# A change to a kernel

A Trainium2 kernel in raw Bass. Each change is traced through the code before it is run; then its result is given, and at the end why.

## The inputs

The reference program's inputs, by name, type and shape:

~~~text
L0_attn_x: float32 [16, 256, 128]
L0_attn_W_in: float32 [384, 128]
L0_attn_W_out: float32 [128, 128]
L0_ffn_W1: float32 [8, 128, 512]
L0_ffn_b1: float32 [8, 512]
L0_ffn_W2: float32 [8, 512, 128]
L0_ffn_b2: float32 [8, 128]
L0_ffn_Wr: float32 [128, 8]
L0_ffn_br: float32 [8]
L1_attn_norm_w: float32 [128]
L1_attn_in_w: float32 [256, 128]
L1_attn_in_b: float32 [256]
L1_attn_gate_w: float32 [256, 128]
L1_attn_gate_b: float32 [256]
L1_attn_b_w: float32 [256, 256]
L1_attn_b_b: float32 [256]
L1_attn_c_w: float32 [256, 256]
L1_attn_c_b: float32 [256]
L1_attn_d_w: float32 [256, 256]
L1_attn_d_b: float32 [256]
L1_attn_out_w: float32 [128, 256]
L1_attn_out_b: float32 [128]
L1_attn_a_log: float32 [256]
L1_ffn_Wq: float32 [128, 2560]
L1_ffn_Wkv: float32 [128, 5120]
L1_ffn_Ws: float32 [128, 40]
L1_ffn_Wd: float32 [128, 40]
L1_ffn_Wo: float32 [64, 640]
L2_attn_wq: float32 [128, 64]
L2_attn_wk: float32 [128, 64]
L2_attn_wv: float32 [128, 64]
L2_attn_fcq_w: float32 [64, 1024]
L2_attn_fcq_b: float32 [1024]
L2_attn_fck_w: float32 [64, 1024]
L2_attn_fck_b: float32 [1024]
L2_attn_fcv_w: float32 [64, 1024]
L2_attn_fcv_b: float32 [1024]
L2_attn_fco_w: float32 [1024, 128]
L2_attn_fco_b: float32 [128]
L2_ffn_Wg: float32 [128, 8]
L2_ffn_W1: float32 [8, 128, 256]
L2_ffn_b1: float32 [8, 256]
L2_ffn_W2: float32 [8, 256, 128]
L2_ffn_b2: float32 [8, 128]
L3_attn_Wq: float32 [128, 128]
L3_attn_Wk: float32 [128, 128]
L3_attn_Wv: float32 [128, 128]
L3_attn_Wb: float32 [4, 128]
L3_attn_conv_q: float32 [128, 4]
L3_attn_conv_k: float32 [128, 4]
L3_attn_conv_v: float32 [128, 4]
L3_attn_fir_s: float32 [4, 32, 3]
L3_attn_fir_m: float32 [4, 32, 15]
L3_attn_fir_l: float32 [4, 32, 63]
L3_attn_gate_w: float32 [4, 5, 128]
L3_attn_gate_b: float32 [4, 5]
L3_attn_log_temp: float32 [4, 1]
L3_attn_eps_param: float32 [4, 1]
L3_attn_norm_w: float32 [32]
L3_attn_Wo: float32 [128, 128]
L3_ffn_Wg: float32 [128, 8]
L3_ffn_W_in: float32 [8, 128, 512]
L3_ffn_W_out: float32 [8, 256, 128]
~~~

## The kernel

This version passes the check below. Parts that the changes do not touch are left out, as marked.

~~~python
import numpy as np
import concourse.bass as bass
from concourse import mybir
from contextlib import ExitStack
F32 = mybir.dt.float32
ALU = mybir.AluOpType
ACT = mybir.ActivationFunctionType
AX = mybir.AxisListType
LAYERS = [0, 1, 2, 3]
P = 128
BATCH, SEQ = 16, 256
TOKENS = BATCH * SEQ
GW = 512
GROUPS = TOKENS // GW
BPG = GW // SEQ
TPG = GW // P
TILES = TOKENS // P
EXPERTS = 8
REGION_WORDS = (10300, 12200)
WORK_WORDS = 21800
GATE_RING = 4
EXP_AND_LN = "natural_log_exp_and_others"
class Waits:
    def __init__(self, eng):
        self.eng, self.seen = eng, {}
    def wait_ge(self, sem, n):
        if n > 0 and self.seen.get(sem.name, 0) < n:
            self.seen[sem.name] = n
            self.eng.wait_ge(sem, n)
class Arena:
    def __init__(self, tensor, words, at=0):
        self.tensor, self.words, self.at = tensor, words, at
# ... lines 33 to 37 left out
    def ring(self, count, n=GW):
        return [self.take(n) for _ in range(count)]
def mm(pe, out, lhsT, rhs, first=True, last=True):
    return pe.matmul(out, lhsT, rhs, start=first, stop=last, skip_group_check=True)
def event(slot, start, step, lag, count):
    n, rest = divmod(slot - start - lag, step)
# ... lines 44 to 50 left out
def cols(t, g):
    return t[:, g * GW:(g + 1) * GW]
class Shared:
    def __init__(self, nc, ctx, ins, out):
        self.nc, self.ctx, self.ins, self.out = nc, ctx, ins, out
        self.xT = self.sb("x_channels", [P, TOKENS])
        self.xn = self.sb("normed_channels", [P, TOKENS])
        c = self.sb("constants", [P, 2 * P + 16])
        self.const = c
        self.ident, self.mean_w = c[:, 0:P], c[:, P:2 * P]
# ... lines 61 to 63 left out
        self.work = self.sb("work", [P, WORK_WORDS])
        self.bank = [ctx.enter_context(nc.psum_tensor(f"bank{i}", [P, GW], F32)) for i in range(8)]
        self.sem = {}
# ... lines 67 to 72 left out
    def sb(self, name, shape):
        return self.ctx.enter_context(self.nc.sbuf_tensor(name, shape, F32))
# ... lines 75 to 90 left out
class Norm:
    def __init__(self, k, n, squares):
        self.k, self.n, self.sq = k, n, squares
        self.mean, self.var = k.bank[0:2], k.bank[2:4]
# ... lines 95 to 139 left out
                v.tensor_tensor(cols(k.xn, g), cols(k.xn, g), self.sq[g % 3], ALU.mult).then_inc(s["ln_done"], 1)
class Router:
    def __init__(self, k, n, nth, weights, bank, work, steps, label):
        self.k, self.n, self.nth, self.w, self.bank = k, n, nth, weights, bank
        self.width = TILES * EXPERTS
        self.logit, self.prob, self.tmp, self.first, self.second = work.ring(5, self.width)
        self.col = work.take(TILES)
        self.gates = work.take(self.width)
        self.steps = steps
        self.at = sum(steps[:nth])
        self.staging = work.ring(2)
        self.rows = k.nc.dram_tensor(f"gate_rows_{label}", (EXPERTS, TOKENS), F32).ap()
# ... lines 152 to 158 left out
    def scalar_exp(self, a, on):
        s = self.k.sem
        on.wait_ge(s["route"], self.at + 3)
        a.activation(self.prob, self.logit, ACT.Exp).then_inc(s["probs"], 1)
# ... lines 163 to 166 left out
    def vector_softmax(self, v, on, bias=None):
        s, at = self.k.sem, self.at
# ... lines 169 to 171 left out
            v.tensor_copy(self.logit, bank).then_inc(s["route"], 1)
# ... lines 173 to 176 left out
        v.tensor_reduce(self.col, by_expert(self.logit), AX.X, ALU.max).then_inc(s["route"], 1)
        yield
        on.wait_ge(s["route"], at + 2)
        v.tensor_tensor(by_expert(self.logit), by_expert(self.logit), self.per_tile(self.col), ALU.subtract).then_inc(s["route"], 1)
# ... lines 181 to 183 left out
        v.tensor_reduce(self.col, by_expert(self.prob), AX.X, ALU.add).then_inc(s["route"], 1)
# ... lines 185 to 188 left out
        v.tensor_tensor(by_expert(self.prob), by_expert(self.prob), self.per_tile(self.col), ALU.mult).then_inc(s["route"], 1)
        yield
    def vector_first(self, v, on, mask, score, at):
        s = self.k.sem
        on.wait_ge(s["route"], at)
        v.tensor_reduce(self.col, by_expert(score), AX.X, ALU.max).then_inc(s["route"], 1)
        yield
        on.wait_ge(s["route"], at + 1)
        v.tensor_tensor(by_expert(self.tmp), by_expert(score), self.per_tile(self.col), ALU.is_equal).then_inc(s["route"], 1)
        yield
        on.wait_ge(s["route"], at + 2)
        v.tensor_tensor(by_expert(self.tmp), by_expert(self.tmp), self.weight(), ALU.mult).then_inc(s["route"], 1)
        yield
        on.wait_ge(s["route"], at + 3)
        v.tensor_reduce(self.col, by_expert(self.tmp), AX.X, ALU.max).then_inc(s["route"], 1)
        yield
        on.wait_ge(s["route"], at + 4)
        v.tensor_tensor(by_expert(mask), by_expert(self.tmp), self.per_tile(self.col), ALU.is_equal).then_inc(s["route"], 1)
        yield
    def vector_normalise(self, v, on, at, floor=None):
        s = self.k.sem
        on.wait_ge(s["route"], at)
        v.tensor_reduce(self.col, by_expert(self.gates), AX.X, ALU.add).then_inc(s["route"], 1)
# ... lines 212 to 215 left out
            v.tensor_scalar(self.col, self.col, floor, None, ALU.max).then_inc(s["route"], 1)
        on.wait_ge(s["route"], at + 1)
        v.reciprocal(self.col, self.col).then_inc(s["route"], 1)
        yield
        on.wait_ge(s["route"], at + 2)
        v.tensor_tensor(by_expert(self.gates), by_expert(self.gates), self.per_tile(self.col), ALU.mult).then_inc(s["route"], 1)
        yield
    def tensor_rows(self, pe, on, turned):
        k, s = self.k, self.k.sem
        end = self.at + self.steps[self.nth]
        for g in range(GROUPS):
            on.wait_ge(s["route"], end - GROUPS)
            on.wait_ge(s["route"], end - GROUPS + g)
            for i in range(TPG):
                t = TPG * g + i
                last = pe.transpose(self.bank[0:EXPERTS, i * P:(i + 1) * P],
                                    self.gates[:, t * EXPERTS:(t + 1) * EXPERTS], k.ident)
            last.then_inc(turned, 1)
            yield
    def vector_rows(self, v, on, turned):
        s, end = self.k.sem, self.at + self.steps[self.nth]
        for g in range(GROUPS):
            on.wait_ge(turned, g + 1)
            on.wait_ge(s[f"rows_landed{g % 2}"], 16 * (GROUPS // 2 * self.nth + g // 2))
            v.tensor_copy(self.staging[g % 2][0:EXPERTS, :], self.bank[0:EXPERTS, :]).then_inc(s["route"], 1)
            yield
    def sync_rows(self, sp, on):
        s, end = self.k.sem, self.at + self.steps[self.nth]
        for g in range(GROUPS):
            on.wait_ge(s["route"], end - GROUPS + g + 1)
            sp.dma_start(cols(self.rows, g), self.staging[g % 2][0:EXPERTS, :]).then_inc(s[f"rows_landed{g % 2}"], 16)
    def wait_rows(self, on):
# ... lines 248 to 260 stand in the diff
        self.s = {what: k.sem[f"{label}_{what}"] for what in kinds}
        self.fetched0, self.rows0 = k.gates_fetched, k.rows_fetched
        k.gates_fetched += GROUPS * EXPERTS
        k.rows_fetched += GROUPS * (b2 is not None)
    def sync_fetch(self, sp, on, g, e):
        k, s, n = self.k, self.s, g * EXPERTS + e
        i = (self.fetched0 + n) % GATE_RING
        self.router.wait_rows(on)
        on.wait_ge(s["gated"], (n - GATE_RING + 1) * self.nf)
        src = cols(self.router.rows, g)[e:e + 1, :].broadcast_to([P, GW])
        sp.dma_start(self.gate[i], src).then_inc(k.sem[f"gate_landed{i}"], 16)
    def sync_rows(self, sp, on, g):
        k = self.k
        on.wait_ge(self.s["down"], (g - 1) * (self.units + 1))
        i = (self.rows0 + g) % 2
        sp.dma_start(self.rows[g % 2][0:EXPERTS, :], cols(self.router.rows, g)).then_inc(k.sem[f"gate_row_landed{i}"], 16)
    def sync(self, sp, on):
        for g in range(GROUPS):
            for e in range(EXPERTS):
                self.sync_fetch(sp, on, g, e)
            if self.b2 is not None:
                self.sync_rows(sp, on, g)
    def tensor_up(self, pe, on, g, u):
        s, n, e, f = self.s, g * self.units + u, u // self.nf, u % self.nf
        x = cols(self.k.xn, g)
        b = self.up[n % len(self.up)]
        on.wait_ge(s["act"], n - len(self.up) + 1)
        last = mm(pe, b[:, :], self.W1(e, f), x)
        if self.second is not None:
            last.then_inc(s["up"], 1)
            on.wait_ge(s["second"], n)
            last = mm(pe, self.second[:, :], self.W1(e, self.nf + f), x)
        last.then_inc(s["up"], 1)
    def ups(self):
        return 2 if self.second is not None else 1
    def scalar_act(self, a, on, g, u):
        s, n = self.s, g * self.units + u
        on.wait_ge(s["up"], n * self.ups() + 1)
        h = self.hidden[n % len(self.hidden)]
        self.wait_hidden(on, n)
        kw = {} if self.b1 is None else {"bias": self.b1[:, u:u + 1]}
        a.activation(h, self.up[n % len(self.up)][:, :], self.func, **kw).then_inc(s["act"], 1)
    def wait_hidden(self, on, n):
        m = n - len(self.hidden)
        if m >= 0:
            per = self.units + (self.b2 is not None)
            on.wait_ge(self.s["down"], m // self.units * per + m % self.units + 1)
    def vector_gate(self, v, on, g, u):
        s, n, e = self.s, g * self.units + u, u // self.nf
        h = self.hidden[n % len(self.hidden)]
        on.wait_ge(s["act"], n + 1)
        if self.second is not None:
            on.wait_ge(s["up"], 2 * n + 2)
            v.tensor_tensor(h, h, self.second[:, :], ALU.mult).then_inc(s["second"], 1)
            return
        self.wait_gate(on, g, e)
        v.tensor_tensor(h, h, self.gate[(self.fetched0 + g * EXPERTS + e) % GATE_RING], ALU.mult).then_inc(s["gated"], 1)
# ... lines 318 to 326 left out
    def tensor_down(self, pe, on, g, u):
        s, n = self.s, g * self.units + u
        acc = self.acc[g % len(self.acc)]
# ... lines 330 to 332 left out
        end = u == self.units - 1
        mm(pe, acc[:, :], self.W2(u // self.nf, u % self.nf), self.hidden[n % len(self.hidden)],
           first=u == 0, last=end and self.b2 is None).then_inc(s["down"], 1)
# ... lines 336 to 341 left out
    def scalar_silu(self, a, on, g):
        s = self.s
        on.wait_ge(s["down"], (g + 1) * self.downs())
        on.wait_ge(self.k.sem["residual"], GROUPS * self.n + g - 1)
        a.activation(self.silu[g % 2], self.acc[g % len(self.acc)][:, :], ACT.Silu).then_inc(s["silu"], 1)
    def vector_residual(self, v, on, g, mixed, mixed_ready):
        s, k = self.s, self.k
        on.wait_ge(s["silu"], g + 1)
        on.wait_ge(mixed_ready, g + 1)
        v.tensor_tensor(self.silu[g % 2], self.silu[g % 2], mixed, ALU.mult).then_inc(s["mixed"], 1)
        on.wait_ge(s["mixed"], g + 1)
        x = cols(k.xT, g)
        v.tensor_tensor(x, x, self.silu[g % 2], ALU.add).then_inc(k.sem["residual"], 1)
# ... lines 355 to 366 left out
def layer0_constants():
    beta = chebyshev_weights()
    sums = np.zeros((P, L0_ORDERS, L0_ROWS), np.float32)
# ... lines 370 to 375 left out
class Layer0:
    def __init__(self, k, n, nth):
        self.k, self.n = k, n
        take, work = k.arena(0).take, k.arena("work")
        self.W1 = take(EXPERTS * 512).rearrange("p (e f) -> p e f", e=EXPERTS)
        self.W2 = take(EXPERTS * L0_FF * P).rearrange("p (e c d) -> p e c d", e=EXPERTS, c=L0_FF)
        self.b1 = take(EXPERTS * L0_FF)
        self.b2 = take(P)
# ... lines 384 to 386 left out
        at = L0_ORDERS * L0_ROWS
# ... lines 388 to 395 left out
        self.mixed = work.ring(2)
        self.norm = Norm(k, n, [self.T[0][0], self.T[0][1], self.T[1][0]])
        self.router = Router(k, n, nth, self.Wr, k.bank[7], work, k.route_steps, "L0")
        self.ffn = Experts(k, n, self.router, "l0", L0_FF, lambda e, f: self.W1[:, e, f * P:(f + 1) * P],
                           lambda e, f: self.W2[:, e, f, :], ACT.Gelu, self.b1, self.b2[0:EXPERTS, :],
                           k.bank[4:6], k.bank[6:7], work)
        self.proj, self.sums = k.bank[0:2], k.bank[2:4]
# ... lines 403 to 408 left out
        for dst, src in ((self.Wr, ins["L0_Wr"][:, :]), (self.br, ins["L0_br"][:, :].broadcast_to([P, EXPERTS])),
                         (self.Win, ins["L0_Win"][:, :]), (self.Wout, ins["L0_Wout"][:, :]), (self.b1, ins["L0_b1"][:, :]),
                         (self.b2[0:EXPERTS, :], ins["L0_b2"][:, :]), (self.consts, ins["L0_consts"][:, :])):
# ... lines 412 to 415 left out
    SMALL, BIG = 16 * 7, 16 * 16
# ... lines 417 to 446 left out
    def scalar_attention(self, a, on, g):
        s = self.k.sem
        for i in range(2):
# ... lines 450 to 453 left out
            a.activation(self.T[0][i], self.proj[i][:, :], ACT.Copy,
                         scale=float(1.0 / np.sqrt(np.float32(L0_DH)))).then_inc(s["l0_scaled"], 1)
# ... lines 456 to 459 left out
        for _ in range(8):
# ... lines 461 to 546 left out
        yield from r.vector_softmax(v, on, bias=self.br)
        yield from r.vector_first(v, on, r.gates, r.logit, r.at + 6)
        on.wait_ge(s["route"], r.at + 11)
        v.tensor_tensor(r.gates, r.gates, r.prob, ALU.mult).then_inc(s["route"], 1)
# ... lines 551 to 556 left out
        for _ in self.tensor_attention(pe, on, 0):
            pass
        for _ in self.router.tensor_rows(pe, on, s["l0_turned"]):
# ... lines 560 to 576 left out
        for _ in beside:
# ... lines 578 to 592 left out
        route = self.route_vector(v, on)
        for _ in range(4):
            next(route)
        for _ in self.vector_attention(v, on, 0):
            pass
        for _ in route:
# ... lines 599 to 613 left out
    def sync(self, sp, on):
        self.router.sync_rows(sp, on)
        self.ffn.sync(sp, on)
# ... lines 617 to 628 left out
class Layer1:
    def __init__(self, k, n, nth):
        self.k, self.n = k, n
        take, work = k.arena(1).take, k.arena("work")
# ... lines 633 to 635 left out
        self.cols = take(16)
# ... lines 637 to 650 left out
        self.p, self.pt, self.o = work.ring(2), work.ring(2), work.ring(2)
        self.kept, self.heads_mixed, self.at = work.ring(2), work.ring(2, L1_E * L1_DH), work.ring(2, 3 * P)
        self.fo, self.mixed = work.take(GW), work.ring(2)
        self.xr, self.u, self.h = work.take(GW), work.ring(2), work.ring(2)
        self.mx, self.rs = work.ring(4, 8), work.ring(2, 2 * L1_H)
        self.norm = Norm(k, n, self.prod)
        b = k.bank
        self.b_prod, self.b_turn, self.b_score, self.b_pt, self.b_o, self.b_misc = b[0:2], b[2], b[3], b[4], b[5:7], b[7]
# ... lines 659 to 664 left out
    SMALL, BIG = 16 * 7, 16 * 6
    def load(self, sp, on):
        s, ins = self.k.sem, self.k.ins
        for dst, src in ((self.Iw, ins["L1_Iw"][:, :]), (self.Gw, ins["L1_Gw"][:, :]), (self.cols, ins["L1_cols"][:, :])):
# ... lines 669 to 714 left out
        a.activation(self.xr, b, ACT.Ln, bias=k.eps_rms).then_inc(s["l1_rstd"], 1)
        on.wait_ge(s["l1_rstd"], 2 * g + 1)
        a.activation(self.xr, self.xr, ACT.Exp, scale=-0.5).then_inc(s["l1_rstd"], 1)
# ... lines 718 to 780 left out
        s, done, at = self.k.sem, self.k.sem["l1_picks"], L1_PICKS * g
# ... lines 782 to 826 left out
    def unit(p):
        bt, u = divmod(p, L1_UNITS)
        i, kind, e = u // 15, u // 5 % 3, u % 5
        return bt, i, kind, e
    def sum_of(self, p):
        bt, i, kind, e = self.unit(p)
# ... lines 833 to 845 left out
        bt, i, kind, e = self.unit(p)
# ... lines 847 to 850 left out
    def vector_product(self, v, on, p):
        s = self.k.sem
        bt, i, kind, e = self.unit(p)
# ... lines 854 to 862 left out
        else:
            dst = self.product_of(p)
# ... lines 865 to 882 left out
    def turn_of(self, p):
        bt, i, kind, e = self.unit(p)
        return None if kind == 2 or e < L1_E - 1 else 4 * bt + 2 * i + kind
    def tensor_turn(self, pe, on, p):
        s, n = self.k.sem, self.turn_of(p)
        if n is None:
            return
        on.wait_ge(s["l1_add_pool"], 3 * (p // 5) + 3)
        on.wait_ge(s["l1_turned"], 2 * n)
        for m in range(4):
            last = pe.transpose(self.b_turn[:, m * P:(m + 1) * P], self.sum_of(p)[:, m * P:(m + 1) * P], self.k.ident)
        last.then_inc(s["l1_turn_mm"], 1)
    def scalar_turn(self, a, on, p):
# ... lines 896 to 898 left out
        bt, i, kind, e = self.unit(p)
        on.wait_ge(s["l1_turn_mm"], n + 1)
        on.wait_ge(s["l1_score_mm"], L1_H * (bt - 1))
        for half in range(2):
            dst = self.turned[bt % 2][kind][half].rearrange("p (m t) -> p m t", t=SEQ)[:, :, i * P:(i + 1) * P]
            src = self.b_turn[:, half * SEQ:(half + 1) * SEQ].rearrange("p (m t) -> p m t", t=P)
            a.activation(dst, src, ACT.Copy, scale=L1_DH ** -0.5 if kind == 0 else 1.0).then_inc(s["l1_turned"], 1)
    def tensor_score(self, pe, on, n):
        s, bt, h = self.k.sem, n // L1_H, n % L1_H
        m, r = h // 2, (h % 2) * L1_DH
        q, kk = [self.turned[bt % 2][kind][m // 2][r:r + L1_DH, (m % 2) * SEQ:(m % 2 + 1) * SEQ] for kind in range(2)]
# ... lines 910 to 914 left out
    def vector_max(self, v, on, n):
        s = self.k.sem
        on.wait_ge(s["l1_score_mm"], n + 1)
        on.wait_ge(s["l1_exp"], 2 * (n - 3))
        v.tensor_reduce(self.mx[n % 4][:, 0:2], self.b_score[:, :].rearrange("p (i j) -> p i j", j=SEQ), AX.X, ALU.max,
                        negate=True).then_inc(s["l1_max"], 1)
    def sums(self, bt):
        return self.rs[bt % 2].rearrange("p (h i) -> p h i", i=2)
    def scalar_exp(self, a, on, n):
        s, bt, h = self.k.sem, n // L1_H, n % L1_H
        on.wait_ge(s["l1_max"], n + 1)
        on.wait_ge(s["l1_pt_mm"], n - 1)
        on.wait_ge(s["l1_o"], 2 * (bt - 1))
        for i in range(2):
            c = slice(i * SEQ, (i + 1) * SEQ)
            a.activation(self.p[n % 2][:, c], self.b_score[:, c], ACT.Exp, bias=self.mx[n % 4][:, i:i + 1],
                         accum_out=self.sums(bt)[:, h, i:i + 1]).then_inc(s["l1_exp"], 1)
    def wait_turned_scores(self, on, n):
        if n >= 0:
            if n % 4 == 0:
                on.wait_ge(self.k.sem["l1_pt"], n // 4 + 1)
            else:
                on.wait_ge(self.k.sem["l1_pt_act"], n - n // 4)
# ... lines 938 to 941 left out
        for jc in range(2):
# ... lines 943 to 1020 left out
    def scalar_silu(self, a, on, g):
        s = self.k.sem
        on.wait_ge(s["l1_fo"], TPG * (g + 1))
        a.activation(self.fo, self.fo, ACT.Silu).then_inc(s["l1_silu"], 1)
    def vector_residual(self, v, on, g):
        k, s = self.k, self.k.sem
        on.wait_ge(s["l1_silu"], g + 1)
        on.wait_ge(s["l1_mixed"], g + 1)
        v.tensor_tensor(self.fo, self.fo, self.mixed[g % 2], ALU.mult).then_inc(s["l1_gated"], 1)
        on.wait_ge(s["l1_gated"], g + 1)
        v.tensor_tensor(cols(k.xT, g), cols(k.xT, g), self.fo, ALU.add).then_inc(s["residual"], 1)
# ... lines 1032 to 1049 left out
        for slot in range(self.SLOTS):
# ... lines 1051 to 1075 left out
        a.activation(self.a_log, self.a_log, ACT.Sigmoid, scale=-1.0).then_inc(s["l1_decay"], 1)
        self.scalar_route(a, on, 0)
        beside = None
        for slot in range(self.SLOTS):
# ... lines 1080 to 1131 left out
    def gpsimd(self, gp, on):
        s = self.k.sem
        on.wait_ge(s["residual"], GROUPS * self.n)
# ... lines 1135 to 1141 left out
    def sync(self, sp, on):
        pass
def layouts1(a):
# ... lines 1145 to 1150 left out
    kv = a["L1_ffn_Wkv"].reshape(P, 2, H * E * DH)
    return {"L1_Iw": T("L1_attn_in_w"), "L1_Gw": T("L1_attn_gate_w"), "L1_Bw": T("L1_attn_b_w"),
            "L1_Cw": T("L1_attn_c_w"), "L1_Dw": T("L1_attn_d_w"), "L1_Ow": T("L1_attn_out_w"), "L1_cols": cols16,
            "L1_Wsd": np.concatenate([a["L1_ffn_Ws"], a["L1_ffn_Wd"]], axis=1),
            "L1_Wq": by_one(a["L1_ffn_Wq"]), "L1_Wk": by_one(kv[:, 0]), "L1_Wv": by_one(kv[:, 1]),
# ... lines 1156 to 1163 stand in the diff
        region, work = k.arena(0), k.arena("work")
        take = region.take
        self.Wqk, self.Wv = take(P), take(L2_DH)
        self.Fqk, self.Fv, self.Fv_b = take(2 * GW), take(2 * GW), take(2 * GW)
        self.Fo = take(L2_PAIRS * P).rearrange("p (c n) -> p c n", c=L2_PAIRS)
        c = take(2 * L2_PAIRS + 1)
        self.cols, self.q_b, self.k_b, self.o_b = c, c[:, 0:8], c[:, 8:16], c[:, 16:17]
        self.W1 = take(EXPERTS * L2_FF * P).rearrange("p (e f) -> p e f", e=EXPERTS)
        self.W2 = take(EXPERTS * L2_FF * P).rearrange("p (e c d) -> p e c d", e=EXPERTS, c=L2_FF)
        self.b1, self.b2, self.Wg = take(EXPERTS * L2_FF), take(P), take(EXPERTS)
# ... lines 1174 to 1187 stand in the diff
    def load(self, sp, on):
        s, ins = self.k.sem, self.k.ins
        for dst, src in ((self.Wg, ins["L2_Wg"][:, :]), (self.Wqk, ins["L2_Wqk"][:, :]), (self.Wv, ins["L2_Wv"][:, :]),
                         (self.cols, ins["L2_cols"][:, :]), (self.Fqk, ins["L2_Fqk"][:, :]),
                         (self.Fv[0:L2_DH, :], ins["L2_Fv"][:, :]),
                         (self.Fv_b, ins["L2_Fv_b"][:, :].broadcast_to([P, L2_HEADS * L2_DH])),
                         (self.Fo, ins["L2_Fo"][:, :].rearrange("(c p) n -> p c n", p=P))):
            sp.dma_start(dst, src).then_inc(s["l2_small"], 16)
        sp.dma_start(self.b1, ins["L2_b1"][:, :]).then_inc(s["l2_big"], 16)
        sp.dma_start(self.b2[0:EXPERTS, :], ins["L2_b2"][:, :]).then_inc(s["l2_big"], 16)
# ... lines 1198 to 1355 stand in the diff
        s = self.k.sem
        g, m = divmod(pair, L2_PAIRS)
        on.wait_ge(s["l2_o"], pair + 1)
        if m == 0:
            on.wait_ge(s["l2_mixed"], g)
        mm(pe, self.b_fo[:, :], self.Fo[:, m, :], self.o[pair % 2], first=m == 0, last=m == L2_PAIRS - 1).then_inc(s["l2_fold"], 1)
# ... lines 1362 to 1369 stand in the diff
        yield from r.vector_softmax(v, on)
        on.wait_ge(s["route"], r.at + 6)
        v.tensor_copy(r.logit, r.prob).then_inc(s["route"], 1)
        yield
        yield from r.vector_first(v, on, r.first, r.logit, r.at + 7)
        on.wait_ge(s["route"], r.at + 12)
        v.scalar_tensor_tensor(out=r.logit, in0=r.first, scalar=-4.0, in1=r.logit, op0=ALU.mult, op1=ALU.add).then_inc(s["route"], 1)
        yield
        yield from r.vector_first(v, on, r.second, r.logit, r.at + 13)
        on.wait_ge(s["route"], r.at + 18)
        v.tensor_tensor(r.tmp, r.first, r.second, ALU.add).then_inc(s["route"], 1)
        yield
        on.wait_ge(s["route"], r.at + 19)
        v.tensor_tensor(r.gates, r.tmp, r.prob, ALU.mult).then_inc(s["route"], 1)
# ... lines 1384 to 1443 stand in the diff
        route = self.vector_route(v, on)
# ... lines 1445 to 1467 stand in the diff
            "L2_Fv_b": a["L2_attn_fcv_b"].reshape(1, -1), "L2_Fo": a["L2_attn_fco_w"],
            "L2_cols": np.concatenate([columns(a["L2_attn_" + n]) for n in ("fcq_b", "fck_b", "fco_b")], axis=1),
            "L2_Wg": a["L2_ffn_Wg"], "L2_W1": a["L2_ffn_W1"], "L2_W2": a["L2_ffn_W2"],
            "L2_b1": columns(a["L2_ffn_b1"]), "L2_b2": a["L2_ffn_b2"]}
L3_H, L3_D, L3_CONV, L3_FIRS, L3_CHUNK, L3_PATHS, L3_LEVELS, L3_FF = 4, 32, 4, (3, 15, 63), 32, 5, 5, 2
L3_LMAX = max(L3_FIRS)
L3_CPT, L3_CHUNKS = P // L3_CHUNK, SEQ // L3_CHUNK
# ... lines 1475 to 1492 left out
def nth(table, g, what):
# ... lines 1494 to 1521 left out
class Layer3:
    def __init__(self, k, n, nth_router):
        self.k, self.n = k, n
        region, even, work = k.arena(1), k.arena(0), k.arena("work")
# ... lines 1526 to 1567 left out
    SMALL, BIG = 16 * 8, 16 * 9
# ... lines 1569 to 1624 left out
    def vector_paths(self, v, on, half):
# ... lines 1626 to 1628 left out
        rows = pr.rearrange("p (n w) -> p n w", w=L3_PATHS)
# ... lines 1630 to 1716 left out
    def tensor_front(self, pe, on, g, slot):
# ... lines 1718 to 1726 left out
        if slot in (4, 5):
            what = "qk"[slot - 4]
# ... lines 1729 to 1731 left out
        if slot in (7, 8, 9):
            src, what, ready = ((self.kk[g % 2], "nat k", "unit k"), (self.kb, "nat kb", "kb"), (self.beta, "nat vb", "vb"))[slot - 7]
# ... lines 1734 to 1738 left out
    def scalar_front(self, a, on, g, slot):
        k, s, b, done = self.k, self.k.sem, self.b_misc[:, :], self.k.sem["l3_front_act"]
        CP, VP = L3_CONV - 1, L3_LMAX - 1
        qk = (self.q[g % 2], self.kk[g % 2])
# ... lines 1743 to 1754 left out
        if slot in (2, 3):
            what = "qk"[slot - 2]
# ... lines 1757 to 2123 left out
    def expert_unit(self, slot, lag):
        n = slot - L3_HIDE - lag
        g, rest = divmod(n, L3_PERIOD)
        return (g, rest // 2) if 0 <= g < GROUPS and rest % 2 == 0 and rest < 2 * self.ffn.units else None
# ... lines 2128 to 2224 left out
    def sync(self, sp, on):
        self.router.sync_rows(sp, on)
        self.ffn.sync(sp, on)
# ... lines 2228 to 2238 left out
ROUTE_STEPS = {0: 20, 2: 31, 3: 58}
# ... lines 2240 to 2291 left out
def kernel(**inputs):
# ... lines 2293 to 2296 left out
    ins = {name: nc.dram_tensor(f"in_{name}", a.shape, mybir.dt.from_np(a.dtype), kind="ExternalInput").ap()
# ... lines 2298 to 2302 left out
~~~

## The check

Each version is built for the chip and then run in the instruction-level simulator with its race detector on. The run must end, and the outputs must be finite and agree with the reference within bounds. A version can fail by a data race, a semaphore race, a deadlock, NaN or inf, wrong values, a read of memory that it has not written, or a refusal by the build. The simulator fills memory that was never written with NaN and refuses most reads of bytes that still belong to an earlier tile.

## Change 1, to the kernel above

~~~diff
--- before.py
+++ after.py
@@ -248,13 +248,14 @@
         for i in range(2):
             on.wait_ge(self.k.sem[f"rows_landed{i}"], 16 * GROUPS // 2 * (self.nth + 1))
 class Experts:
-    def __init__(self, k, n, router, label, nf, W1, W2, func, b1, b2, up, acc, work, second=None):
+    def __init__(self, k, n, router, label, nf, W1, W2, func, b1, b2, up, acc, work, second=None,
+                 hidden=None, rows=None, silu=None):
         self.k, self.n, self.router, self.nf, self.W1, self.W2 = k, n, router, nf, W1, W2
         self.func, self.b1, self.b2, self.up, self.acc, self.second = func, b1, b2, up, acc, second
-        self.hidden = work.ring(5)
+        self.hidden = hidden or work.ring(5)
         self.gate = work.ring(GATE_RING)
-        self.rows = work.ring(2) if b2 is not None else None
-        self.silu = work.ring(2)
+        self.rows = rows or (work.ring(2) if b2 is not None else None)
+        self.silu = silu or work.ring(2)
         self.units = EXPERTS * nf
         kinds = ("up", "act", "gated", "down", "silu", "mixed") + ("second",) * (second is not None)
         k.signals(*[f"{label}_{what}" for what in kinds])
@@ -1156,8 +1157,7 @@
             "L1_Wo": a["L1_ffn_Wo"].reshape(DH, E, P).transpose(1, 0, 2).reshape(E * DH, P)}
 L2_HEADS, L2_DH, L2_FF = 16, 64, 2
 L2_PAIRS = L2_HEADS // 2
-L2_UNITS = 2 * BPG * L2_PAIRS
-L2_HIDE = 20
+L2_UNITS = BPG * L2_PAIRS
 class Layer2:
     def __init__(self, k, n, nth):
         self.k, self.n = k, n
@@ -1174,14 +1174,15 @@
         self.zqk, self.zv = work.ring(2), region.take(GW)
         self.v = [work.ring(2) for _ in range(TPG)]
         self.q, self.kk = work.ring(2), work.ring(2)
-        self.p, self.pt, self.o, self.mixed = work.ring(4), work.ring(2), work.ring(2), region.ring(2)
-        self.mx, self.rs = work.ring(4, 8), work.ring(4, 8)
+        self.p, self.pt, self.o, self.mixed = work.ring(6), work.ring(4), region.ring(2), work.ring(GROUPS)
+        self.mx, self.rs = work.ring(8, 8), work.ring(4, 8)
         self.norm = Norm(k, n, self.p[0:3])
         b = k.bank
-        self.b_score, self.b_turn, self.b_o, self.b_misc, self.b_fo = b[0:2], b[2], b[3], b[4], b[5]
-        self.router = Router(k, n, nth, self.Wg, b[7], work, k.route_steps, "L2")
+        self.b_score, self.b_turn, self.b_o, self.b_misc, self.b_fo = (b[0:2], b[2:4]), b[4], b[5], b[6], b[7]
+        self.router = Router(k, n, nth, self.Wg, self.b_misc, work, k.route_steps, "L2")
         self.ffn = Experts(k, n, self.router, "l2_ffn", L2_FF, lambda e, f: self.W1[:, e, f * P:(f + 1) * P],
-                           lambda e, f: self.W2[:, e, f, :], ACT.Relu, self.b1, self.b2[0:EXPERTS, :], b[6:7], b[7:8], work)
+                           lambda e, f: self.W2[:, e, f, :], ACT.Relu, self.b1, self.b2[0:EXPERTS, :], b[0:4], b[4:6], work,
+                           hidden=self.p[0:5], rows=[self.p[5], self.kk[0]], silu=self.q)
         k.signals("l2_small", "l2_big", "l2_turned", "l2_misc", "l2_z", "l2_v", "l2_qk", "l2_score", "l2_max", "l2_exp",
                   "l2_sum", "l2_p", "l2_pt_mm", "l2_pt", "l2_pt_act", "l2_pv", "l2_o", "l2_fold", "l2_mixed")
     SMALL, BIG = 16 * 8, 16 * 11
@@ -1198,158 +1199,169 @@
         sp.dma_start(self.W1, ins["L2_W1"].rearrange("e d f -> d e f")).then_inc(s["l2_big"], 16)
         for e in range(EXPERTS):
             sp.dma_start(self.W2[:, e, :, :], ins["L2_W2"][e, :, :].rearrange("(c p) d -> p c d", p=P)).then_inc(s["l2_big"], 16)
-    VALUES = {8: (0, 1), 9: (1, 1), 12: (2, 1), 13: (3, 1), 24: (0, 0), 25: (1, 0), 28: (2, 0), 29: (3, 0)}
+    def shared(self, slot):
+        g, rest = divmod(slot, L2_UNITS)
+        if rest in (10, 11) and g + 1 < GROUPS:
+            yield "z", g + 1, rest - 10
+        if 4 <= rest < 8 and 0 <= g < GROUPS:
+            yield "v", g, rest
+        if 12 <= rest and g + 1 < GROUPS:
+            yield "v", g + 1, rest - 12
+        n, half = divmod(slot + 2, 2)
+        if 0 <= n < L2_PAIRS * GROUPS:
+            yield "qk", n // L2_PAIRS, 2 * (n % L2_PAIRS) + half
+    def shared_count(self, slot, kind):
+        at = 0
+        for t in range(self.FIRST, slot + 1):
+            for what, _, _ in self.shared(t):
+                at += 1
+                if t == slot and what == kind:
+                    return at
+    def wait_shared(self, on, sem, n):
+        on.wait_ge(*self.shared_free)
+        self.shared_free = (self.k.sem[sem], n)
     def tensor_shared(self, pe, on, slot):
         s, b = self.k.sem, self.b_misc
-        g, rest = divmod(slot, L2_UNITS)
-        if rest in (20, 21) and g + 1 < GROUPS:
-            self.wait_shared(on)
-            w, rows = (self.Wv, L2_DH) if rest == 20 else (self.Wqk, P)
-            on.wait_ge(s["ln_done"], GROUPS * self.n + g + 2)
-            mm(pe, b[0:rows, :], w, cols(self.k.xn, g + 1)).then_inc(s["l2_misc"], 1)
-            self.shared_free = (s["l2_z"], 2 * (g + 1) + rest - 19)
-        if rest in self.VALUES:
-            i, c = self.VALUES[rest]
-            group = g + (c == 0)
-            if 0 <= group < GROUPS:
-                self.wait_shared(on)
-                on.wait_ge(s["l2_z"], 2 * group + 1)
-                mm(pe, b[:, :], self.zv[0:L2_DH, i * P:(i + 1) * P],
+        for kind, g, i in self.shared(slot):
+            if kind == "z":
+                w, rows = ((self.Wv, L2_DH), (self.Wqk, P))[i]
+                self.wait_shared(on, "l2_z", 2 * g + i + 1)
+                on.wait_ge(s["ln_done"], GROUPS * self.n + g + 1)
+                mm(pe, b[0:rows, :], w, cols(self.k.xn, g)).then_inc(s["l2_misc"], 1)
+            if kind == "v":
+                c, t = divmod(i, TPG)
+                self.wait_shared(on, "l2_v", 8 * g + i + 1)
+                on.wait_ge(s["l2_z"], 2 * g + 1)
+                mm(pe, b[:, :], self.zv[0:L2_DH, t * P:(t + 1) * P],
                    self.Fv[0:L2_DH, c * GW:(c + 1) * GW]).then_inc(s["l2_misc"], 1)
-                self.shared_free = (s["l2_v"], 8 * group + 4 * c + i + 1)
-        n, half = divmod(slot + 2, 4)
-        if half < 2 and 0 <= n < L2_PAIRS * GROUPS:
-            group, m = divmod(n, L2_PAIRS)
-            r = half * L2_DH
-            self.wait_shared(on)
-            on.wait_ge(s["l2_z"], 2 * group + 2)
-            mm(pe, b[:, :], self.Fqk[r:r + L2_DH, m * P:(m + 1) * P],
-               self.zqk[group % 2][r:r + L2_DH, :]).then_inc(s["l2_misc"], 1)
-            self.shared_free = (s["l2_qk"], 2 * n + half + 1)
-    def wait_shared(self, on):
-        if self.shared_free is not None:
-            on.wait_ge(*self.shared_free)
-    def shared_count(self, slot, kind):
-        at = 0
-        for t in range(-12, slot + 1):
-            g, rest = divmod(t, L2_UNITS)
-            if rest in (20, 21) and g + 1 < GROUPS:
-                at += 1
-            if t == slot and kind == "z":
-                return at
-            if rest in self.VALUES and 0 <= g + (self.VALUES[rest][1] == 0) < GROUPS:
-                at += 1
-            if t == slot and kind == "v":
-                return at
-            if (t + 2) % 4 < 2 and 0 <= (t + 2) // 4 < L2_PAIRS * GROUPS:
-                at += 1
-        return at
+            if kind == "qk":
+                m, half = divmod(i, 2)
+                r = half * L2_DH
+                self.wait_shared(on, "l2_qk", 2 * L2_PAIRS * g + i + 1)
+                on.wait_ge(s["l2_z"], 2 * g + 2)
+                mm(pe, b[:, :], self.Fqk[r:r + L2_DH, m * P:(m + 1) * P], self.zqk[g % 2][r:r + L2_DH, :]).then_inc(s["l2_misc"], 1)
+    def tensor_rows(self, pe, on):
+        k, s, r = self.k, self.k.sem, self.router
+        end = r.at + r.steps[r.nth]
+        for g in range(GROUPS):
+            on.wait_ge(s["route"], end - GROUPS)
+            self.wait_shared(on, "route", end - GROUPS + g + 1)
+            for i in range(TPG):
+                t = TPG * g + i
+                last = pe.transpose(self.b_misc[0:EXPERTS, i * P:(i + 1) * P], r.gates[:, t * EXPERTS:(t + 1) * EXPERTS], k.ident)
+            last.then_inc(s["l2_turned"], 1)
+            yield
     def scalar_shared(self, a, on, slot):
         s = self.k.sem
-        g, rest = divmod(slot, L2_UNITS)
-        if rest not in (20, 21) or g + 1 >= GROUPS:
-            return
-        on.wait_ge(s["l2_misc"], self.shared_count(slot, "z"))
-        if rest == 20:
-            on.wait_ge(s["l2_v"], 8 * (g + 1))
-            a.activation(self.zv[0:L2_DH, :], self.b_misc[0:L2_DH, :], ACT.Copy).then_inc(s["l2_z"], 1)
-        else:
-            on.wait_ge(s["l2_qk"], 2 * L2_PAIRS * g)
-            a.activation(self.zqk[(g + 1) % 2], self.b_misc[:, :], ACT.Copy).then_inc(s["l2_z"], 1)
+        for kind, g, i in self.shared(slot):
+            if kind == "z":
+                on.wait_ge(s["l2_misc"], self.shared_count(slot, "z"))
+                if i == 0:
+                    on.wait_ge(s["l2_v"], 8 * g)
+                    a.activation(self.zv[0:L2_DH, :], self.b_misc[0:L2_DH, :], ACT.Copy).then_inc(s["l2_z"], 1)
+                else:
+                    on.wait_ge(s["l2_qk"], 2 * L2_PAIRS * (g - 1))
+                    a.activation(self.zqk[g % 2], self.b_misc[:, :], ACT.Copy).then_inc(s["l2_z"], 1)
     def vector_shared(self, v, on, slot):
         s = self.k.sem
-        g, rest = divmod(slot, L2_UNITS)
-        if rest in self.VALUES:
-            i, c = self.VALUES[rest]
-            group = g + (c == 0)
-            if 0 <= group < GROUPS:
+        for kind, g, i in self.shared(slot):
+            if kind == "v":
+                c, t = divmod(i, TPG)
                 on.wait_ge(s["l2_misc"], self.shared_count(slot, "v"))
-                on.wait_ge(s["l2_pv"], L2_UNITS * (group - 1) + L2_UNITS // 2 * (c + 1))
-                v.tensor_tensor(self.v[i][c], self.b_misc[:, :], self.Fv_b[:, c * GW:(c + 1) * GW], ALU.add).then_inc(s["l2_v"], 1)
-        n, half = divmod(slot + 2, 4)
-        if half < 2 and 0 <= n < L2_PAIRS * GROUPS:
-            m = n % L2_PAIRS
-            on.wait_ge(s["l2_misc"], self.shared_count(slot, "qk"))
-            on.wait_ge(s["l2_score"], 4 * (n - 1))
-            dst, bias, scale = ((self.q, self.q_b, L2_DH ** -0.5), (self.kk, self.k_b, 1.0))[half]
-            v.tensor_scalar(dst[n % 2], self.b_misc[:, :], bias[:, m:m + 1], scale, ALU.add, ALU.mult).then_inc(s["l2_qk"], 1)
+                on.wait_ge(s["l2_pv"], L2_UNITS * (g - 1) + L2_UNITS // 2 * (c + 1))
+                v.tensor_tensor(self.v[t][c], self.b_misc[:, :], self.Fv_b[:, c * GW:(c + 1) * GW], ALU.add).then_inc(s["l2_v"], 1)
+            if kind == "qk":
+                m, half = divmod(i, 2)
+                n = L2_PAIRS * g + m
+                on.wait_ge(s["l2_misc"], self.shared_count(slot, "qk"))
+                on.wait_ge(s["l2_score"], 4 * (n - 1))
+                dst, bias, scale = ((self.q, self.q_b, L2_DH ** -0.5), (self.kk, self.k_b, 1.0))[half]
+                v.tensor_scalar(dst[n % 2], self.b_misc[:, :], bias[:, m:m + 1], scale, ALU.add, ALU.mult).then_inc(s["l2_qk"], 1)
     @staticmethod
     def unit(n):
-        return n // L2_UNITS, n // 4 % L2_PAIRS, n // 2 % BPG, n % 2
+        return n // L2_UNITS, n // BPG % L2_PAIRS, n % BPG
     def tensor_score(self, pe, on, n):
         s = self.k.sem
-        g, m, b, half = self.unit(n)
-        r, pair = half * L2_DH, n // 4
-        q, kk = [a[pair % 2][r:r + L2_DH, b * SEQ:(b + 1) * SEQ] for a in (self.q, self.kk)]
+        g, m, b = self.unit(n)
+        pair, t = n // BPG, slice(b * SEQ, (b + 1) * SEQ)
         on.wait_ge(s["l2_qk"], 2 * pair + 2)
-        on.wait_ge(s["l2_exp"], 2 * (n - 1))
+        on.wait_ge(s["l2_exp"], 4 * (n - 1))
         for i in range(2):
-            last = mm(pe, self.b_score[n % 2][:, i * SEQ:(i + 1) * SEQ], q[:, i * P:(i + 1) * P], kk)
-        last.then_inc(s["l2_score"], 1)
-    def vector_max(self, v, on, n):
-        s = self.k.sem
-        on.wait_ge(s["l2_score"], n + 1)
-        on.wait_ge(s["l2_exp"], 2 * (n - 3))
-        v.tensor_reduce(self.mx[n % 4][:, 0:2], self.b_score[n % 2][:, :].rearrange("p (i j) -> p i j", j=SEQ), AX.X, ALU.max,
-                        negate=True).then_inc(s["l2_max"], 1)
-    def scalar_exp(self, a, on, n):
-        s = self.k.sem
-        on.wait_ge(s["l2_max"], n + 1)
-        on.wait_ge(s["l2_pt_mm"], n - 3)
+            for half in range(2):
+                r = slice(half * L2_DH, (half + 1) * L2_DH)
+                q, kk = self.q[pair % 2][r, t], self.kk[pair % 2][r, t]
+                last = mm(pe, self.b_score[n % 2][half][:, i * SEQ:(i + 1) * SEQ], q[:, i * P:(i + 1) * P], kk)
+                if i == 1:
+                    last.then_inc(s["l2_score"], 1)
+    def vector_max(self, v, on, n, half):
+        s, h = self.k.sem, 2 * n + half
+        on.wait_ge(s["l2_score"], h + 1)
+        on.wait_ge(s["l2_exp"], 2 * (h - 7))
+        v.tensor_reduce(self.mx[h % 8][:, 0:2], self.b_score[n % 2][half][:, :].rearrange("p (i j) -> p i j", j=SEQ), AX.X,
+                        ALU.max, negate=True).then_inc(s["l2_max"], 1)
+    def sums(self, n, half, i):
+        at = 2 * half + i
+        return self.rs[n % 4][:, at:at + 1]
+    def scalar_exp(self, a, on, n, half):
+        s, h = self.k.sem, 2 * n + half
+        on.wait_ge(s["l2_max"], h + 1)
+        on.wait_ge(s["l2_pt_mm"], h - 5)
+        on.wait_ge(s["l2_p"], 4 * (n - 3))
         for i in range(2):
             c = slice(i * SEQ, (i + 1) * SEQ)
-            a.activation(self.p[n % 4][:, c], self.b_score[n % 2][:, c], ACT.Exp, bias=self.mx[n % 4][:, i:i + 1],
-                         accum_out=self.rs[n % 4][:, i:i + 1]).then_inc(s["l2_exp"], 1)
-    def vector_normalise(self, v, on, n):
-        s, rs, p = self.k.sem, self.rs[n % 4], self.p[n % 4]
-        on.wait_ge(s["l2_exp"], 2 * n + 2)
-        v.reciprocal(rs[:, 0:2], rs[:, 0:2]).then_inc(s["l2_sum"], 1)
+            a.activation(self.p[h % 6][:, c], self.b_score[n % 2][half][:, c], ACT.Exp, bias=self.mx[h % 8][:, i:i + 1],
+                         accum_out=self.sums(n, half, i)).then_inc(s["l2_exp"], 1)
+    def vector_inverse(self, v, on, n):
+        s, rs = self.k.sem, self.rs[n % 4][:, 0:4]
+        on.wait_ge(s["l2_exp"], 4 * n + 4)
+        v.reciprocal(rs, rs).then_inc(s["l2_sum"], 1)
+    def gpsimd_normalise(self, gp, on, n):
+        s = self.k.sem
         on.wait_ge(s["l2_sum"], n + 1)
-        for i in range(2):
-            c = slice(i * SEQ, (i + 1) * SEQ)
-            v.tensor_scalar(p[:, c], p[:, c], rs[:, i:i + 1], None, ALU.mult).then_inc(s["l2_p"], 1)
-    @staticmethod
-    def turned_on_vector(n):
-        return n % 2 == 0
-    def wait_turned_scores(self, on, n):
-        if n >= 0:
-            on.wait_ge(self.k.sem["l2_pt" if self.turned_on_vector(n) else "l2_pt_act"], n // 2 + 1)
-    def tensor_turn(self, pe, on, n):
-        s = self.k.sem
-        on.wait_ge(s["l2_p"], 2 * n + 2)
-        self.wait_turned_scores(on, n - 1)
+        for half in range(2):
+            p = self.p[(2 * n + half) % 6]
+            for i in range(2):
+                c = slice(i * SEQ, (i + 1) * SEQ)
+                gp.tensor_scalar(p[:, c], p[:, c], self.sums(n, half, i), None, ALU.mult).then_inc(s["l2_p"], 1)
+    def wait_turned_scores(self, on, h):
+        if h >= 0:
+            on.wait_ge(self.k.sem[("l2_pt", "l2_pt_act")[h % 2]], h // 2 + 1)
+    def tensor_turn(self, pe, on, n, half):
+        s, h = self.k.sem, 2 * n + half
+        on.wait_ge(s["l2_p"], 2 * h + 2)
+        self.wait_turned_scores(on, h - 1)
         for jc in range(2):
             for i in range(2):
                 last = pe.transpose(self.b_turn[:, jc * SEQ + i * P:jc * SEQ + (i + 1) * P],
-                                    self.p[n % 4][:, i * SEQ + jc * P:i * SEQ + (jc + 1) * P], self.k.ident)
+                                    self.p[h % 6][:, i * SEQ + jc * P:i * SEQ + (jc + 1) * P], self.k.ident)
         last.then_inc(s["l2_pt_mm"], 1)
     def vector_turned(self, v, on, n):
-        if self.turned_on_vector(n):
-            s = self.k.sem
-            on.wait_ge(s["l2_pt_mm"], n + 1)
-            on.wait_ge(s["l2_pv"], n - 1)
-            v.tensor_copy(self.pt[n % 2], self.b_turn[:, :]).then_inc(s["l2_pt"], 1)
+        s, h = self.k.sem, 2 * n
+        on.wait_ge(s["l2_pt_mm"], h + 1)
+        on.wait_ge(s["l2_pv"], n - 1)
+        v.tensor_copy(self.pt[h % 4], self.b_turn[:, :]).then_inc(s["l2_pt"], 1)
     def scalar_turned(self, a, on, n):
-        if not self.turned_on_vector(n):
-            s = self.k.sem
-            on.wait_ge(s["l2_pt_mm"], n + 1)
-            on.wait_ge(s["l2_pv"], n - 1)
-            a.activation(self.pt[n % 2], self.b_turn[:, :], ACT.Copy).then_inc(s["l2_pt_act"], 1)
+        s, h = self.k.sem, 2 * n + 1
+        on.wait_ge(s["l2_pt_mm"], h + 1)
+        on.wait_ge(s["l2_pv"], n - 1)
+        a.activation(self.pt[h % 4], self.b_turn[:, :], ACT.Copy).then_inc(s["l2_pt_act"], 1)
     def tensor_times_v(self, pe, on, n):
         s = self.k.sem
-        g, m, b, half = self.unit(n)
-        h, r = 2 * m + half, half * L2_DH
-        c = slice((h % 8) * L2_DH, (h % 8 + 1) * L2_DH)
-        self.wait_turned_scores(on, n)
-        on.wait_ge(s["l2_v"], 8 * g + 4 * (h // 8) + 4)
-        on.wait_ge(s["l2_o"], n // 4)
+        g, m, b = self.unit(n)
+        self.wait_turned_scores(on, 2 * n)
+        self.wait_turned_scores(on, 2 * n + 1)
+        on.wait_ge(s["l2_v"], 8 * g + 4 * (m // 4) + 4)
+        on.wait_ge(s["l2_o"], n // BPG)
         for jc in range(2):
-            last = mm(pe, self.b_o[r:r + L2_DH, b * SEQ:(b + 1) * SEQ], self.v[2 * b + jc][h // 8][:, c],
-                      self.pt[n % 2][:, jc * SEQ:(jc + 1) * SEQ], first=jc == 0, last=jc == 1)
+            for half in range(2):
+                h, r = 2 * m + half, half * L2_DH
+                c = slice((h % 8) * L2_DH, (h % 8 + 1) * L2_DH)
+                last = mm(pe, self.b_o[r:r + L2_DH, b * SEQ:(b + 1) * SEQ], self.v[2 * b + jc][h // 8][:, c],
+                          self.pt[(2 * n + half) % 4][:, jc * SEQ:(jc + 1) * SEQ], first=jc == 0, last=jc == 1)
         last.then_inc(s["l2_pv"], 1)
     def scalar_outputs(self, a, on, pair):
         s = self.k.sem
-        on.wait_ge(s["l2_pv"], 4 * pair + 4)
+        on.wait_ge(s["l2_pv"], 2 * pair + 2)
         on.wait_ge(s["l2_fold"], pair - 1)
         a.activation(self.o[pair % 2], self.b_o[:, :], ACT.Copy).then_inc(s["l2_o"], 1)
     def tensor_fold(self, pe, on, pair):
@@ -1362,8 +1374,7 @@
     def scalar_mixed(self, a, on, g):
         s = self.k.sem
         on.wait_ge(s["l2_fold"], L2_PAIRS * (g + 1))
-        on.wait_ge(s["residual"], GROUPS * self.n + g - 1)
-        a.activation(self.mixed[g % 2], self.b_fo[:, :], ACT.Identity, bias=self.o_b).then_inc(s["l2_mixed"], 1)
+        a.activation(self.mixed[g], self.b_fo[:, :], ACT.Identity, bias=self.o_b).then_inc(s["l2_mixed"], 1)
     def vector_route(self, v, on):
         r, s = self.router, self.k.sem
         on.wait_ge(s["l2_small"], self.SMALL)
@@ -1384,60 +1395,68 @@
         yield
         yield from r.vector_normalise(v, on, r.at + 20)
         yield from r.vector_rows(v, on, s["l2_turned"])
-    FIRST, LAST = -12, L2_UNITS * GROUPS + 32
-    def due(self, slot, lag, count=L2_UNITS * GROUPS):
-        return slot - lag if 0 <= slot - lag < count else None
-    def expert_unit(self, slot, lag):
-        n, odd = divmod(slot - L2_HIDE - lag, 2)
-        return divmod(n, self.ffn.units) if odd == 0 and 0 <= n < GROUPS * self.ffn.units else None
+    FIRST, ROWS, LAST = -6, 11, L2_UNITS * GROUPS + 6
+    ALL = L2_UNITS * GROUPS
+    def due(self, slot, lag):
+        return slot - lag if 0 <= slot - lag < self.ALL else None
     def pair_end(self, slot, lag):
         n = slot - lag
-        return n // 4 if 0 <= n < L2_UNITS * GROUPS and n % 4 == 3 else None
+        return n // BPG if 0 <= n < self.ALL and n % BPG == BPG - 1 else None
     def tensor(self, pe, on):
         s = self.k.sem
-        self.shared_free = None
         self.norm.tensor(pe, on)
         on.wait_ge(s["l2_small"], self.SMALL)
         self.router.tensor_logits(pe, on)
+        self.shared_free = (s["route"], self.router.at + 1)
         on.wait_ge(s["ln_done"], GROUPS * (self.n + 1))
-        on.wait_ge(s["l2_big"], self.BIG)
-        rows = self.router.tensor_rows(pe, on, s["l2_turned"])
+        rows = self.tensor_rows(pe, on)
         for slot in range(self.FIRST, self.LAST):
-            self.tensor_shared(pe, on, slot)
             if (n := self.due(slot, 0)) is not None:
                 self.tensor_score(pe, on, n)
-            if (n := self.due(slot, 4)) is not None:
-                self.tensor_turn(pe, on, n)
-            if (n := self.due(slot, 6)) is not None:
+            if (n := self.due(slot, 2)) is not None:
+                self.tensor_turn(pe, on, n, 0)
+            self.tensor_shared(pe, on, slot)
+            if (n := self.due(slot, 3)) is not None:
                 self.tensor_times_v(pe, on, n)
-            if slot >= 5:
+            if (n := self.due(slot, 2)) is not None:
+                self.tensor_turn(pe, on, n, 1)
+            if slot >= self.ROWS:
                 next(rows, None)
-            if (u := self.expert_unit(slot, 0)) is not None:
-                self.ffn.tensor_up(pe, on, *u)
-            if (u := self.expert_unit(slot, 4)) is not None:
-                self.ffn.tensor_down(pe, on, *u)
-            if (n := self.pair_end(slot, 8)) is not None:
+            if (n := self.pair_end(slot, 4)) is not None:
                 self.tensor_fold(pe, on, n)
+        on.wait_ge(s["l2_big"], self.BIG)
+        on.wait_ge(s["l2_exp"], 4 * self.ALL)
+        on.wait_ge(s["l2_o"], self.ALL // BPG)
+        units = GROUPS * self.ffn.units
+        for n in range(units + 3):
+            if n < units:
+                self.ffn.tensor_up(pe, on, *divmod(n, self.ffn.units))
+            if n >= 3:
+                self.ffn.tensor_down(pe, on, *divmod(n - 3, self.ffn.units))
     def scalar(self, a, on):
         s = self.k.sem
         self.norm.scalar(a, on)
         on.wait_ge(s["l2_small"], self.SMALL)
         self.router.scalar_exp(a, on)
+        for slot in range(self.FIRST, self.LAST):
+            if (n := self.due(slot, 0)) is not None:
+                self.scalar_exp(a, on, n, 0)
+                self.scalar_exp(a, on, n, 1)
+            self.scalar_shared(a, on, slot)
+            if (n := self.due(slot, 2)) is not None:
+                self.scalar_turned(a, on, n)
+            if (n := self.pair_end(slot, 3)) is not None:
+                self.scalar_outputs(a, on, n)
+            if (n := self.pair_end(slot, 4)) is not None and n % L2_PAIRS == L2_PAIRS - 1:
+                self.scalar_mixed(a, on, n // L2_PAIRS)
         on.wait_ge(s["l2_big"], self.BIG)
-        for slot in range(self.FIRST, self.LAST):
-            self.scalar_shared(a, on, slot)
-            if (n := self.due(slot, 1)) is not None:
-                self.scalar_exp(a, on, n)
-            if (n := self.due(slot, 4)) is not None:
-                self.scalar_turned(a, on, n)
-            if (n := self.pair_end(slot, 6)) is not None:
-                self.scalar_outputs(a, on, n)
-            if (u := self.expert_unit(slot, 0)) is not None:
-                self.ffn.scalar_act(a, on, *u)
-            if (n := self.pair_end(slot, 8)) is not None and n % L2_PAIRS == L2_PAIRS - 1:
-                self.scalar_mixed(a, on, n // L2_PAIRS)
-            if (u := self.expert_unit(slot, 4)) is not None and u[1] == self.ffn.units - 1:
-                self.ffn.scalar_silu(a, on, u[0])
+        on.wait_ge(s["l2_pt_mm"], 2 * self.ALL)
+        units = GROUPS * self.ffn.units
+        for n in range(units + 3):
+            if n < units:
+                self.ffn.scalar_act(a, on, *divmod(n, self.ffn.units))
+            if n >= 3 and (n - 3) % self.ffn.units == self.ffn.units - 1:
+                self.ffn.scalar_silu(a, on, (n - 3) // self.ffn.units)
     def vector(self, v, on):
         s = self.k.sem
         self.norm.vector(v, on)
@@ -1445,23 +1464,37 @@
         for _ in range(4):
             next(route)
         for slot in range(self.FIRST, self.LAST):
+            if (n := self.due(slot, 0)) is not None:
+                self.vector_max(v, on, n, 0)
+                self.vector_max(v, on, n, 1)
+            if (n := self.due(slot, 1)) is not None:
+                self.vector_inverse(v, on, n)
+            if (n := self.due(slot, 2)) is not None:
+                self.vector_turned(v, on, n)
             self.vector_shared(v, on, slot)
-            if (n := self.due(slot, 0)) is not None:
-                self.vector_max(v, on, n)
-            if (n := self.due(slot, 2)) is not None:
-                self.vector_normalise(v, on, n)
-            if (n := self.due(slot, 4)) is not None:
-                self.vector_turned(v, on, n)
             next(route, None)
-            if (u := self.expert_unit(slot, 1)) is not None:
-                self.ffn.vector_gate(v, on, *u)
-            if (u := self.expert_unit(slot, 5)) is not None and u[1] == self.ffn.units - 1:
-                self.ffn.vector_residual(v, on, u[0], self.mixed[u[0] % 2], s["l2_mixed"])
+        units = GROUPS * self.ffn.units
+        for n in range(units + 3):
+            if n < units:
+                self.ffn.vector_gate(v, on, *divmod(n, self.ffn.units))
+            if n >= 3 and (n - 3) % self.ffn.units == self.ffn.units - 1:
+                g = (n - 3) // self.ffn.units
+                self.ffn.vector_residual(v, on, g, self.mixed[g], s["l2_mixed"])
     def gpsimd(self, gp, on):
-        pass
+        for n in range(self.ALL):
+            self.gpsimd_normalise(gp, on, n)
     def sync(self, sp, on):
+        s = self.k.sem
         self.router.sync_rows(sp, on)
-        self.ffn.sync(sp, on)
+        for e in range(GATE_RING):
+            self.ffn.sync_fetch(sp, on, 0, e)
+        on.wait_ge(s["l2_pt_mm"], 2 * self.ALL)
+        for g in range(GROUPS):
+            for e in range(EXPERTS):
+                if (g, e) >= (0, GATE_RING):
+                    self.ffn.sync_fetch(sp, on, g, e)
+                if e == 1:
+                    self.ffn.sync_rows(sp, on, g)
 def layouts2(a):
     return {"L2_Wqk": np.concatenate([a["L2_attn_wq"], a["L2_attn_wk"]], axis=1), "L2_Wv": a["L2_attn_wv"],
             "L2_Fqk": np.concatenate([a["L2_attn_fcq_w"], a["L2_attn_fck_w"]], axis=0), "L2_Fv": a["L2_attn_fcv_w"],
~~~

### Trace

1. The diff, in order.
- `Experts.__init__`: optional `hidden`, `rows`, `silu`.
- `L2_UNITS` becomes BPG*L2_PAIRS = 16; a unit now covers both heads of a pair.
- Layer2 buffers: `p` 6, `pt` 4, `mixed` 8 in work; `o` moves to the region; `mx` 8.
- Banks: scores 0-3, turn 4, o 5, misc plus router 6, fold 7. Experts: up 0-3, acc 4-5, hidden `p[0:5]`, rows `[p[5], kk[0]]`, silu `q`.
- `shared`, `shared_count`, `wait_shared`, a new `tensor_rows`: users of bank 6.
- Score, max, exp, inverse, GpSimd normalise, turn and times-v get new semaphore counts.
- `scalar_mixed` loses its residual wait.
- Loops: slots -6..133, `ROWS` = 11, experts after attention; sync is split.

2. Space. Work: zqk 2, v 8, q and kk 4, p 6, pt 4, mixed 8 = 32 tiles, or 16384 words. mx and rs add 96, router 5*256+32+256+1024 = 2592, gates 2048: 21120 words = 84480 bytes, against 21800 words = 87200 bytes. That is within 5 KiB of the limit and fits. The region swaps two tiles for two.

3. Scores. `on.wait_ge(s["l2_exp"], 4 * (n - 1))` covers unit n-2, the last user of `b_score[n % 2]`. Increments come at i=1 for half 0 and then half 1, so `l2_score >= h + 1` means that half is complete. The halves use different row tiles, but always different banks. The Trainium skill's PSUM page forbids different row tiles in one bank at one time; these never meet there.

4. Softmax buffers. `mx[h % 8]`: the wait 2*(h-7) covers h-8. `p[h % 6]`: `l2_pt_mm >= h - 5` covers h-6. `rs[n % 4]`: `l2_p >= 4 * (n - 3)` covers the GpSimd reads of n-4. GpSimd waits `l2_sum >= n + 1`, behind a reciprocal that waited `4 * n + 4` exps. Its operands are p and rs, both SBUF, so the PSUM prohibition is not touched. `tensor_turn` waits `l2_p >= 2 * h + 2`. For h=255 that is 512, and 128*4 = 512.

5. Turned scores. Does bank 4 get rewritten early? `wait_turned_scores(on, h - 1)` selects the vector or scalar semaphore by parity, count (h-1)//2+1. `pt[h % 4]` was used by unit n-2, covered by `l2_pv >= n - 1`. Closed.

6. times-v. Half 0 writes partitions 0-63 and half 1 writes 64-127 of bank 5, so interleaved groups lie in different quadrants and `first` for one leaves the other's bits alone. For b=1 the clear reaches the finished b=0 columns' bits, not their data. `l2_o >= n // BPG` guards the next pair. Fold and outputs follow 2*pair+2 and pair-1 correctly.

7. Shared bank by hand. Slot -6: divmod(-6,16) = (-1,10), z(0,0). Slot -5: z(0,1). Slots -4..-1: v 0..3, with qk(0,0) and qk(0,1) at -2 and -1. Score 0 at slot 0 finds `l2_qk` 2. Slots 4..7: v 4..7; times-v of unit 8 runs at slot 11. A middle trip, group 3: z at 42 and 43, v at 44..47, qk from 46. The last qk is at slot 125 for pair 63. v c=1 at 16g+4 needs `l2_pv` 16g, reached by times-v at slot 16g+2. zv is rewritten after `l2_v` 8g. Closed.

8. Deadlock per slot without rows. Vector does max(s), inverse(s-1), turned(s-2), shared(s). PE does score(s), turn(s-2,0), shared(s), times-v(s-3), turn(s-2,1). Turn half 1 needs vector turned(s-2), which precedes vector shared(s) and needs only turn half 0. Scalar exp(s) needs turns of s-3, made at PE slot s-1. No cycle.

9. Rows now share bank 6: must they align with the vector's route slots? PE emits row 0 at slot 11 and sets `shared_free` to (route, end-7). Slot 12 has v(1,0), which waits on that copy. If vector copied row 0 at the end of slot 12, vector `shared(12)` would first wait for that matmul, which is a cycle. So row 0 must be copied at vector slot 11: the 22nd `next`, after 4 before the loop and 18 for slots -6..11.

10. Count. After softmax the visible yields give 1+5+1+5+1+1 = 14, then normalisation's 3 with its conventional yield. Row 0 is thus call S+18, where S is the number of yields in `vector_softmax`; S must be 4. Two of its yields are visible and lines 173-176, 181-183 and 185-188 are left out, so S cannot be read. The old constants, `FIRST` -12 and `slot >= 5`, also put the 22nd call at the first row slot, but the old row bank was separate and accepts S = 5 too. Four calls before the loop would be exactly the whole softmax if S = 4. This stays open; no printed line shows a cycle.

11. Rows continued, given that alignment: row g at slot 11+g on both engines. Each `wait_shared` takes the previous consumer and vector copies after its `shared`. Rows do not increment `l2_misc`, and `shared_count` omits them. The initial guard (route, at+1) is the logits copy from bank 6. Closed.

12. Expert aliases. PE waits `l2_exp` 512 and `l2_o` 64, and times-v had already waited for both turned copies, so banks 0-5 are free. Scalar waits `l2_pt_mm` 256 before writing `p[0:5]`; sync waits the same before DMA into `p[5]` and `kk[0]`. q is dead by then. Norm's squares `p[0:3]` end before PE passes `ln_done`.

13. Expert progress. Act n needs down n-5; PE lags by 3. Silu for group g needs 17(g+1) downs, finished at iteration 16g+18 on all engines. Row fetch g waits 17(g-1), freeing group g-2's buffer. Gate fetch n waits 2(n-3). Mixed has eight tiles, each written once, so the removed residual wait is not needed.

14. Weighing. Buffers, counts, banks and space close. The riskiest access is the row transpose into `b_misc`, ordered by `self.wait_shared(on, "route", end - GROUPS + g + 1)`. That line closes the memory hazard, while its liveness rests on unprinted yields. The forecast is a pass, with a deadlock at slot 12 as the main alternative.

Verdict before the run: it passes the check (chance of passing: 66 in 100).

### Result

The version passed the check. It also gave the right result on a Trainium2 chip.

## Why change 1 passed

A near version deadlocked:

~~~text
DeadlockException: Deadlock detected!
simulate(): machine quiescent with 24 timeline(s) still parked — deadlock:
  core 0 I-13539: parked on SemWait { wait: SyncWait { sync_type: semaphore, id: 196, ant_name: Some("l2_ffn_up"), wait_mode: sem_ge_imm, wait_value: Some(1), wait_reg: None }, receive_overhead_ns: 8 }
  core 0 I-17440: parked on SemWait { wait: SyncWait { sync_type: semaphore, id: 101, ant_name: Some("residual"), wait_mode: sem_ge_imm, wait_value: Some(24), wait_reg: None }, receive_overhead_ns: 35 }
[cut]
~~~

From that version to this one:

~~~diff
--- before.py
+++ after.py
@@ -1204,5 +1204,5 @@
         if rest in (10, 11) and g + 1 < GROUPS:
             yield "z", g + 1, rest - 10
-        if 4 <= rest < 8 and g >= 0:
+        if 4 <= rest < 8 and 0 <= g < GROUPS:
             yield "v", g, rest
         if 12 <= rest and g + 1 < GROUPS:
~~~

The easiest break is the tail of the slot loop. `LAST = L2_UNITS * GROUPS + 6` is 134, so slots run from -6 to 133, and `divmod` gives g = 8 for slots 128 to 133. There rest is 4 at slot 132 and 5 at slot 133. The line `if 4 <= rest < 8 and 0 <= g < GROUPS:` keeps `shared` silent at both.

The near version had `g >= 0`, the only line that differs, and yielded ("v", 8, 4). PE passes `wait_shared`, since the 128 `l2_qk` increments arrive. It then executes `on.wait_ge(s["l2_z"], 2 * g + 1)`, a wait for 17. `l2_z` gets two increments for each of eight groups, 16 in all. PE never reaches `tensor_up`.

The message shows the consequence. The wait on `l2_ffn_up` for 1 is the first `scalar_act` (n = 0). The wait on `residual` for 24, which is 8 × 3, is likely a later layer waiting for this one. The printed part of the message does not include the `l2_z` wait; the count gives it.

The rule, from the code: a wait may not exceed the increments its semaphore will ever receive. In both versions the three engines follow the same `shared` list, so their agreement is not enough: in the passing version every `l2_z` wait that the list leads to is also within the 16 increments.

The trace in hindsight. The forecast was right. Step 8's "needs only turn half 0" leaves out the wait of `vector_turned` on `l2_pv` for n - 1, which times-v meets at PE slot s-1, so no cycle follows.

The deciding place belongs to step 7, whose walk over the slots stopped at "The last qk is at slot 125 for pair 63" and did not run "v" at slots 132 and 133, though step 1 had the range -6..133. The bound `g < GROUPS` was therefore never named.

Step 10 rested on left-out lines: the yields of `vector_softmax` and one of normalisation. Step 11 depended on that alignment, and step 13's count of 17 downs per group on unprinted `downs()` lines. The pass settles the doubt over a cycle at slot 12: the row copies and row transposes do line up. It also agrees with the bank, buffer and space counts of steps 2 to 6 and 12.

To carry over. When a software-pipelined loop runs past its last group to drain, evaluate each helper's group index and guard on those extra slots, and compare every wait reached there with the total increments its semaphore can receive.
